# Rescheduling of the next image's group-norm statistics steps inside the attention loop, with new waits around the PSUM bank they share

A Trainium2 kernel in raw Bass, reviewed for correctness before it was run.

## The reference

~~~python
import numpy as np
import jax
import jax.numpy as jnp
def _softmax(x, axis=-1):
    return jax.nn.softmax(x, axis=axis)
def _gelu(x):
    return jax.nn.gelu(x, approximate=True)
def _silu(x):
    return jax.nn.silu(x)
def _sigmoid(x):
    return jax.nn.sigmoid(x)
def _layernorm(x, axis=-1, eps=1e-5):
    m = jnp.mean(x, axis=axis, keepdims=True)
    v = jnp.var(x, axis=axis, keepdims=True)
    return (x - m) / jnp.sqrt(v + eps)
def _scatter_add(tgt, idx, src, axis=0):
    return tgt.at[idx].add(src)
def _segment_sum(src, seg, n):
    return jax.ops.segment_sum(src, seg, n)
kernel_name = 'mk_conv_seq_d2_conv_nchw128_4f1c5e'
def setup_inputs(seed: int = 0):
    np.random.seed(seed)
    _w = jnp.asarray
    def _rec_inputs():
        import jax
        import jax.numpy as jnp
        _gk = jax.random.key(seed)
        x = -0.0005207 + 1.001 * jax.random.normal(jax.random.fold_in(_gk, 1), (4, 128, 64, 64), jnp.float32)
        return x
    x = _rec_inputs()
    def _L0_conv_setup():
        import jax, jax.numpy as jnp
        import numpy as np
        NUM_GROUPS = 32
        EPS = 1e-05
        def group_norm(x, w, b):
            B, C, H, W = x.shape
            xg = x.reshape(B, NUM_GROUPS, -1)
            mean = jnp.mean(xg, axis=-1, keepdims=True)
            var = jnp.var(xg, axis=-1, keepdims=True)
            h = ((xg - mean) * jax.lax.rsqrt(var + EPS)).reshape(B, C, H, W)
            return h * w[None, :, None, None] + b[None, :, None, None]
        key = jax.random.key(seed)
        ks = jax.random.split(key, 3)
        B, C, H, W = (4, 128, 64, 64)
        x = jax.random.normal(ks[0], (B, C, H, W), dtype=jnp.float32)
        norm_w = jnp.ones((C,), jnp.float32)
        norm_b = jnp.zeros((C,), jnp.float32)
        qkv_w = jax.random.normal(ks[1], (3 * C, C), dtype=jnp.float32) * C ** (-0.5)
        qkv_b = jnp.zeros((3 * C,), jnp.float32)
        proj_w = jax.random.normal(ks[2], (C, C), dtype=jnp.float32) * C ** (-0.5)
        proj_b = jnp.zeros((C,), jnp.float32)
        return {'x': x, 'norm_w': norm_w, 'norm_b': norm_b, 'qkv_w': qkv_w, 'qkv_b': qkv_b, 'proj_w': proj_w, 'proj_b': proj_b}
    _L0_conv_all = _L0_conv_setup()
    _L0_conv_in = {k: v for k, v in _L0_conv_all.items() if k in ('norm_w', 'norm_b', 'qkv_w', 'qkv_b', 'proj_w', 'proj_b', )}
    del _L0_conv_all
    def _L1_conv_setup():
        import jax, jax.numpy as jnp
        import numpy as np
        def conv2d(x, w, stride=1, padding=1):
            return jax.lax.conv_general_dilated(x, w, (stride, stride), [(padding, padding)] * 2, dimension_numbers=('NCHW', 'OIHW', 'NCHW'))
        def batchnorm(x, g, b, eps=1e-05):
            m = x.mean(axis=(0, 2, 3), keepdims=True)
            v = x.var(axis=(0, 2, 3), keepdims=True)
            return g[None, :, None, None] * (x - m) * jax.lax.rsqrt(v + eps) + b[None, :, None, None]
        def deform_conv(x, offset, w):
            B, C, H, W = x.shape
            N = 9
            xp = jnp.pad(x, ((0, 0), (0, 0), (1, 1), (1, 1)))
            Hp, Wp = (H + 2, W + 2)
            dn = jnp.arange(-1, 2, dtype=x.dtype)
            pn_x = jnp.repeat(dn, 3)
            pn_y = jnp.tile(dn, 3)
            off = offset.transpose(0, 2, 3, 1)
            px = jnp.arange(1, H + 1, dtype=x.dtype)[None, :, None, None] + pn_x + off[..., :N]
            py = jnp.arange(1, W + 1, dtype=x.dtype)[None, None, :, None] + pn_y + off[..., N:]
            px = jnp.clip(px, 0, Hp - 1)
            py = jnp.clip(py, 0, Wp - 1)
            fx = jnp.floor(jax.lax.stop_gradient(px))
            fy = jnp.floor(jax.lax.stop_gradient(py))
            x0 = jnp.clip(fx, 0, Hp - 1)
            x1 = jnp.clip(fx + 1, 0, Hp - 1)
            y0 = jnp.clip(fy, 0, Wp - 1)
            y1 = jnp.clip(fy + 1, 0, Wp - 1)
            xf = xp.reshape(B, C, Hp * Wp)
            def gather(ix, iy):
                idx = (ix * Wp + iy).astype(jnp.int32).reshape(B, 1, -1)
                return jnp.take_along_axis(xf, idx, axis=2).reshape(B, C, H, W, N)
            g_lt = ((1 + (x0 - px)) * (1 + (y0 - py)))[:, None]
            g_rb = ((1 - (x1 - px)) * (1 - (y1 - py)))[:, None]
            g_lb = ((1 + (x0 - px)) * (1 - (y1 - py)))[:, None]
            g_rt = ((1 - (x1 - px)) * (1 + (y0 - py)))[:, None]
            xo = g_lt * gather(x0, y0) + g_rb * gather(x1, y1) + g_lb * gather(x0, y1) + g_rt * gather(x1, y0)
            xo = xo.reshape(B, C, H, W, 3, 3).transpose(0, 1, 2, 4, 3, 5).reshape(B, C, H * 3, W * 3)
            return jax.lax.conv_general_dilated(xo, w, (3, 3), 'VALID', dimension_numbers=('NCHW', 'OIHW', 'NCHW'))
        key = jax.random.key(seed)
        ks = jax.random.split(key, 4)
        B, Cin, P, H, W = (16, 128, 128, 56, 56)
        return {'x': jax.random.normal(ks[0], (B, Cin, H, W), jnp.float32), 'w1': jax.random.normal(ks[1], (P, Cin, 3, 3), jnp.float32) * 0.05, 'g1': jnp.ones((P,), jnp.float32), 'b1': jnp.zeros((P,), jnp.float32), 'w_off': jax.random.normal(ks[2], (18, P, 3, 3), jnp.float32) * 0.01, 'b_off': jnp.zeros((18,), jnp.float32), 'w2': jax.random.normal(ks[3], (P, P, 3, 3), jnp.float32) * 0.05, 'g2': jnp.ones((P,), jnp.float32), 'b2': jnp.zeros((P,), jnp.float32)}
    _L1_conv_all = _L1_conv_setup()
    _L1_conv_in = {k: v for k, v in _L1_conv_all.items() if k in ('w1', 'g1', 'b1', 'w_off', 'b_off', 'w2', 'g2', 'b2', )}
    del _L1_conv_all
    return {
        "x": x,
        "L0_conv_norm_w": _L0_conv_in["norm_w"],
        "L0_conv_norm_b": _L0_conv_in["norm_b"],
        "L0_conv_qkv_w": _L0_conv_in["qkv_w"],
        "L0_conv_qkv_b": _L0_conv_in["qkv_b"],
        "L0_conv_proj_w": _L0_conv_in["proj_w"],
        "L0_conv_proj_b": _L0_conv_in["proj_b"],
        "L1_conv_w1": _L1_conv_in["w1"],
        "L1_conv_g1": _L1_conv_in["g1"],
        "L1_conv_b1": _L1_conv_in["b1"],
        "L1_conv_w_off": _L1_conv_in["w_off"],
        "L1_conv_b_off": _L1_conv_in["b_off"],
        "L1_conv_w2": _L1_conv_in["w2"],
        "L1_conv_g2": _L1_conv_in["g2"],
        "L1_conv_b2": _L1_conv_in["b2"],
    }
def reference(x, L0_conv_norm_w, L0_conv_norm_b, L0_conv_qkv_w, L0_conv_qkv_b, L0_conv_proj_w, L0_conv_proj_b, L1_conv_w1, L1_conv_g1, L1_conv_b1, L1_conv_w_off, L1_conv_b_off, L1_conv_w2, L1_conv_g2, L1_conv_b2):
    import jax
    import jax.numpy as jnp
    def _L0_conv_ref(x, norm_w, norm_b, qkv_w, qkv_b, proj_w, proj_b):
        import jax, jax.numpy as jnp
        import numpy as np
        NUM_GROUPS = 32
        EPS = 1e-05
        def group_norm(x, w, b):
            B, C, H, W = x.shape
            xg = x.reshape(B, NUM_GROUPS, -1)
            mean = jnp.mean(xg, axis=-1, keepdims=True)
            var = jnp.var(xg, axis=-1, keepdims=True)
            h = ((xg - mean) * jax.lax.rsqrt(var + EPS)).reshape(B, C, H, W)
            return h * w[None, :, None, None] + b[None, :, None, None]
        B, C, H, W = x.shape
        N = H * W
        scale = C ** (-0.5)
        h = group_norm(x, norm_w, norm_b)
        qkv = jnp.einsum('bchw,dc->bdhw', h, qkv_w) + qkv_b[None, :, None, None]
        q, k, v = jnp.split(qkv.reshape(B, 3 * C, N), 3, axis=1)
        attn = jax.nn.softmax(jnp.einsum('bcn,bcm->bnm', q, k) * scale, axis=-1)
        out = jnp.einsum('bnm,bcm->bcn', attn, v).reshape(B, C, H, W)
        out = jnp.einsum('bchw,dc->bdhw', out, proj_w) + proj_b[None, :, None, None]
        return x + out
    def _L1_conv_ref(x, w1, g1, b1, w_off, b_off, w2, g2, b2):
        import jax, jax.numpy as jnp
        import numpy as np
        def conv2d(x, w, stride=1, padding=1):
            return jax.lax.conv_general_dilated(x, w, (stride, stride), [(padding, padding)] * 2, dimension_numbers=('NCHW', 'OIHW', 'NCHW'))
        def batchnorm(x, g, b, eps=1e-05):
            m = x.mean(axis=(0, 2, 3), keepdims=True)
            v = x.var(axis=(0, 2, 3), keepdims=True)
            return g[None, :, None, None] * (x - m) * jax.lax.rsqrt(v + eps) + b[None, :, None, None]
        def deform_conv(x, offset, w):
            B, C, H, W = x.shape
            N = 9
            xp = jnp.pad(x, ((0, 0), (0, 0), (1, 1), (1, 1)))
            Hp, Wp = (H + 2, W + 2)
            dn = jnp.arange(-1, 2, dtype=x.dtype)
            pn_x = jnp.repeat(dn, 3)
            pn_y = jnp.tile(dn, 3)
            off = offset.transpose(0, 2, 3, 1)
            px = jnp.arange(1, H + 1, dtype=x.dtype)[None, :, None, None] + pn_x + off[..., :N]
            py = jnp.arange(1, W + 1, dtype=x.dtype)[None, None, :, None] + pn_y + off[..., N:]
            px = jnp.clip(px, 0, Hp - 1)
            py = jnp.clip(py, 0, Wp - 1)
            fx = jnp.floor(jax.lax.stop_gradient(px))
            fy = jnp.floor(jax.lax.stop_gradient(py))
            x0 = jnp.clip(fx, 0, Hp - 1)
            x1 = jnp.clip(fx + 1, 0, Hp - 1)
            y0 = jnp.clip(fy, 0, Wp - 1)
            y1 = jnp.clip(fy + 1, 0, Wp - 1)
            xf = xp.reshape(B, C, Hp * Wp)
            def gather(ix, iy):
                idx = (ix * Wp + iy).astype(jnp.int32).reshape(B, 1, -1)
                return jnp.take_along_axis(xf, idx, axis=2).reshape(B, C, H, W, N)
            g_lt = ((1 + (x0 - px)) * (1 + (y0 - py)))[:, None]
            g_rb = ((1 - (x1 - px)) * (1 - (y1 - py)))[:, None]
            g_lb = ((1 + (x0 - px)) * (1 - (y1 - py)))[:, None]
            g_rt = ((1 - (x1 - px)) * (1 + (y0 - py)))[:, None]
            xo = g_lt * gather(x0, y0) + g_rb * gather(x1, y1) + g_lb * gather(x0, y1) + g_rt * gather(x1, y0)
            xo = xo.reshape(B, C, H, W, 3, 3).transpose(0, 1, 2, 4, 3, 5).reshape(B, C, H * 3, W * 3)
            return jax.lax.conv_general_dilated(xo, w, (3, 3), 'VALID', dimension_numbers=('NCHW', 'OIHW', 'NCHW'))
        out = jax.nn.relu(batchnorm(conv2d(x, w1), g1, b1))
        offsets = conv2d(out, w_off) + b_off[None, :, None, None]
        out = batchnorm(deform_conv(out, offsets, w2), g2, b2)
        return jax.nn.relu(out + x)
    def _gn(v, G=32, eps=1e-5):
        B_, C_, H_, W_ = v.shape
        g = v.reshape(B_, G, C_ // G, H_, W_)
        m = jnp.mean(g, axis=(2, 3, 4), keepdims=True)
        s = jnp.var(g, axis=(2, 3, 4), keepdims=True)
        return ((g - m) / jnp.sqrt(s + eps)).reshape(v.shape)
    def _ln_c(v, eps=1e-6):
        m = jnp.mean(v, axis=1, keepdims=True)
        s = jnp.var(v, axis=1, keepdims=True)
        return (v - m) / jnp.sqrt(s + eps)
    def _ln_t(v, eps=1e-5):
        m = jnp.mean(v, axis=-1, keepdims=True)
        s = jnp.var(v, axis=-1, keepdims=True)
        return (v - m) / jnp.sqrt(s + eps)
    def _to_tokens(v):
        B_, C_, H_, W_ = v.shape
        return v.reshape(B_, C_, H_ * W_).transpose(0, 2, 1)
    def _from_tokens(t, like):
        B_, C_, H_, W_ = like.shape
        return t.transpose(0, 2, 1).reshape(B_, C_, H_, W_)
    x = _L0_conv_ref(x, L0_conv_norm_w, L0_conv_norm_b, L0_conv_qkv_w, L0_conv_qkv_b, L0_conv_proj_w, L0_conv_proj_b)
    x = _L1_conv_ref(x, L1_conv_w1, L1_conv_g1, L1_conv_b1, L1_conv_w_off, L1_conv_b_off, L1_conv_w2, L1_conv_g2, L1_conv_b2)
    return x
_drawn_inputs = setup_inputs
def setup_inputs(seed=0):
    import zlib
    import numpy as np
    out = dict(_drawn_inputs(seed))
    spreads = {'L0_conv_norm_w': (1.0, 0.2),
     'L0_conv_norm_b': (0.0, 0.1),
     'L0_conv_qkv_b': (0.0, 0.1),
     'L0_conv_proj_b': (0.0, 0.1),
     'L1_conv_g1': (1.0, 0.2),
     'L1_conv_b1': (0.0, 0.1),
     'L1_conv_b_off': (0.0, 0.1),
     'L1_conv_g2': (1.0, 0.2),
     'L1_conv_b2': (0.0, 0.1)}
    factors = {}
    for name, (base, spread) in spreads.items():
        noise = np.random.default_rng([zlib.crc32(name.encode()), seed]).standard_normal(out[name].shape)
        drawn = base * np.exp(spread * noise) if base else spread * noise
        out[name] = jnp.asarray(drawn.astype(out[name].dtype))
    for name, factor in factors.items():
        out[name] = (out[name] * factor).astype(out[name].dtype)
    return out
~~~

## The kernel before

This version failed with a data race:

~~~text
PsumBankConflict: PSUM bank conflict (core 0): PE WRITE(psum) and the earlier Activation READ(psum) both use PSUM bank 4, partitions 0-31, and nothing orders them: the earlier instruction is Activation instruction #65 and engine PE is only synchronized with Activation instructions through #64. Two engines may not access one 2048-byte PSUM bank within the same 32-partition quadrant at the same time, reads included and whether or not their bytes overlap (here partitions 0-127 on Activation and 0-127 on PE): the bank is one single-ported RAM per partition and the hardware does not arbitrate. On trn2 the NEFF runs to completion and NRT reports TRAINIUM_NC_ERROR_TYPE_PSUM_COLLISION (NRT_EXEC_COMPLETED_WITH_ERR, code 1004), a colliding read can return corrupted data and a colliding Activation or DVE write is mostly dropped; measured for every pairing of a PE write, an Activation read or write and a DVE read or write in one block, clean across quadrants and across banks. Order the two with a semaphore wait, or put them on different banks. (neuron-cc's scheduler fences such pairs, in a pass concourse does not run; Tile serializes the accesses to each PSUM bank.)
Prior Instruction I-6470 : ACT Activation wait:S[values]>=R[Activation_tmp_6407] out=[dt.float16@probsT_hi_set:[[2048, 128], [1, 512]]] in=[dt.float32@psum_set+2048:[[4096, 128], [1, 512]], 0, 1, 0] func=ActivationFunctionType.Copy  update:S[probsT_hi_ready]++1
[cut]
~~~

Parts that the change does not touch are left out, as marked.

~~~python
import math
import concourse.bass as bass
from concourse import mybir
from contextlib import ExitStack
F32 = mybir.dt.float32
F16 = mybir.dt.float16
I32 = mybir.dt.int32
ALU = mybir.AluOpType
ACT = mybir.ActivationFunctionType
AX = mybir.AxisListType
B, C, HH, WW = 4, 128, 64, 64
N = HH * WW
NG_SIZE = C // 32
EPS = 1e-5
NCH = N // 512
QT = N // 128
CH = 1024
CPT = N // CH
CPI = QT * CPT
VW = 132
EARLY = 8
PSHIFT = 14.0 * math.log(2.0)
TAPS = 9
NOFF = 2 * TAPS
OPEN = 64
TW = 4
GROUPS = B * N // 128
GPI = N // 128
HALF = 16
NHALF = GROUPS // HALF
WR = TW + 2 + 2 * 2
WC = 12
KW = WR * WC
REACH = 2.0
SY = 2 * 6 + 1
SX = 2 * 5 + 1
PASSES = SY * SX
SLOTS = WW // TW + 2
PITCH = TW * SLOTS
GUARD = 64
IMG_ROWS = HH + 2
ROWS = 448
ZREP = ROWS * PITCH * 2 * C // (128 * 768)
NBUF = 4
SECT = ((0, 3), (3, 3), (6, 2))
W_QKV, W_PROJ = 0, 3 * C
W_1 = W_PROJ + C
W_2 = W_1 + TAPS * C
W_OFF = W_2 + TAPS * C
W_MM = W_OFF + TAPS * NOFF
V_NW, V_NB, V_BQ, V_BK, V_BV, V_BP, V_G1, V_B1, V_G2, V_B2 = range(W_MM, W_MM + 10)
W_BOFF = W_MM + 10
W_ALL = W_BOFF + NOFF
K_ID, K_GRP, K_JR = 0, 128, 256
K_JC = K_JR + TAPS * WR
K_LO = K_JC + TAPS * WC
K_SH = K_LO + GPI * NOFF
K_CA = K_SH + 2 * (PASSES + PASSES // 2)
K_CB = K_CA + 6
K_ALL = K_CB + 6
GN_STEPS = 9
L1_VAR1, L1_AB1, L1_MAX, L1_FLAG, L1_VAR2, L1_AB2 = 2, 5, 6, 9, 11, 14
FIN = 5
def build(nc, x, weights, consts, out):
    x1_dram = nc.dram_tensor("x1_scratch", [B, C, N], F32, kind="Internal").ap()
    xt_dram = nc.dram_tensor("xt_scratch", [ROWS * PITCH, 2 * C], F16, kind="Internal").ap()
    out = out.rearrange("b c h w -> b c (h w)")
    x = x.rearrange("b c h w -> b c (h w)")
    ctx = ExitStack()
    with ctx:
        def sem(name):
            return ctx.enter_context(nc.semaphore(name))
        def sb_in(scope, name, shape, dt):
            return scope.enter_context(nc.sbuf_tensor(name, shape, dt))
        WF = sb_in(ctx, "weights_f32", [128, W_ALL], F32)
        WH = sb_in(ctx, "weights_hi", [128, W_MM], F16)
        WL = sb_in(ctx, "weights_lo", [128, W_MM], F16)
        CN = sb_in(ctx, "constants", [128, K_ALL], F32)
        OW1 = sb_in(ctx, "offset_w_hi_lo", [128, TAPS, 2 * NOFF], F16)
        OW2 = sb_in(ctx, "offset_w_hi_zero", [128, TAPS, 2 * NOFF], F16)
        SM = sb_in(ctx, "small", [128, 64], F32)
        ZT = sb_in(ctx, "zeros_f16", [128, 768], F16)
        CNT = sb_in(ctx, "pass_counts", [1, 6], I32)
        HIGH = sb_in(ctx, "offset_high", [128, GPI, NOFF], F32)
        ident = CN[:, K_ID:K_ID + 128]
        l0 = ExitStack()
        XIN = sb_in(l0, "x_image", [128, N], F32)
# ... lines 88 to 95 left out
        P = sb_in(l0, "probs", [128, CPT, CH], F32)
# ... lines 97 to 102 left out
        ACC = sb_in(l0, "values_sum", [128, 2, VW], F32)
        ON = sb_in(l0, "attn_rows", [128, 2, 128], F32)
        RC = sb_in(l0, "sum_inverse", [128, 2, 1], F32)
        XR = sb_in(l0, "x_residual", [128, 2, 128], F32)
        XO = sb_in(l0, "x1_out", [128, 2, 128], F32)
        NM = sb_in(l0, "neg_max", [128, 2, CPT], F32)
        GATE = sb_in(l0, "pool_gate", [128, 1], F32)
        NB = sb_in(l0, "exp_bias", [128, 2, CPT], F32)
        NMF = sb_in(l0, "neg_max_row", [128, 2, 1], F32)
        AL = sb_in(l0, "chunk_factor", [128, 2, CPT], F32)
# ... lines 113 to 115 left out
        Y = sb_in(l1, "y1_then_z", [128, B, N], F32)
        OFF = sb_in(l1, "offsets", [128, B * 32, NOFF], F32)
        BS = sb_in(l1, "bn_stats", [128, B * NCH, 6], F32)
        XS = sb_in(l1, "xt_stage", [128, 2, 4, 2 * C], F16)
        l1a = ExitStack()
        XC = sb_in(l1a, "x1_rows", [128, 4, 512], F32)
        PDh = sb_in(l1a, "padded_hi", [128, HH + 2, WW + 2], F16)
        PDl = sb_in(l1a, "padded_lo", [128, HH + 2, WW + 2], F16)
        HT = sb_in(l1a, "h1_rows", [128, 4, 512], F32)
        OE = sb_in(l1a, "offset_rows", [128, 2, 512], F32)
        OR = sb_in(l1a, "offset_parts", [128, B * 32, 2 * NOFF], F32)
        l1a.close()
        l1b = ExitStack()
        XW = sb_in(l1b, "xt_windows", [128, NBUF, WW // TW, 2 * C], F16)
        HX = sb_in(l1b, "row_hats", [128, 2, HALF, TAPS, WR], F32)
        HY = sb_in(l1b, "col_hats", [128, 2, HALF, TAPS, WC], F32)
        SS = sb_in(l1b, "interp", [128, 2, TAPS, KW], F32)
# ... lines 133 to 138 left out
        FX = sb_in(l1c, "final", [128, 4 * B, N // 4], F32)
        l1c.close()
        l1.close()
        PS = ctx.enter_context(nc.psum_tensor("psum", [128, 8, 512], F32))
# ... lines 143 to 160 left out
        names = dict(
            gn="gn_steps", gp="gn_product", rs="gn_rstd", h32="h_affine", hh="h_hi_ready", hl="h_lo_ready",
            qkv="qkv_product", evh="qkv_hi_ready", evl="qkv_lo_ready",
            S="scores", mx="chunk_max", nb="exp_bias_ready", exp="chunk_exp", nm="row_max", al="factor_ready", ph="probs_hi_ready", pl="probs_lo_ready",
            T="probs_transposed", hi="probsT_hi_ready", lo="probsT_lo_ready",
            av="values", oc="values_added", rc="sum_inverse_ready", on="attn_rows_ready", ft="attn_transposed", x1="x1_ready",
            chi="rows_hi_ready", clo="rows_lo_ready", cv="conv1", ye="y1_ready", bs="y1_stats",
            hA="h1_ready", hp="h1_split", of="offset_conv", oe="offset_rows_ready", ot="offset_transposed",
# ... lines 169 to 182 left out
        def _(sp):
# ... lines 184 to 187 left out
            for b in range(B):
                for t in range(QT):
                    T_ = b * QT + t
                    for j in range(CPT):
                        U = b * CPI + t * CPT + j
# ... lines 193 to 196 left out
                        sp.dma_start_transpose(PDTl[:, j, :, :], PHl[:, j, :]).then_inc(s_tr[j], 16)
                        if t == 0 and j == 3 and b + 1 < B:
                            sp.wait_ge(s["hl"], (b + 1) * NCH + OPEN)
                            sp.dma_start(XIN[:, :], x[b + 1]).then_inc(s_x, 16)
                        if j == 0:
                            sp.wait_ge(s["x1"], T_ - 1 + OPEN)
                            sp.dma_start(XR[:, t % 2, :], x[b, :, 128 * t:128 * t + 128]).then_inc(s_xr[t % 2], 16)
                        if j == 3 and t >= 2:
                            sp.wait_ge(s["x1"], T_ - 1 + OPEN)
                            sp.dma_start(x1_dram[b, :, 128 * t - 256:128 * t - 128], XO[:, t % 2, :]).then_inc(s_xo[t % 2], 16)
                for t in (QT - 2, QT - 1):
                    sp.wait_ge(s["x1"], b * QT + t + 1 + OPEN)
                    sp.dma_start(x1_dram[b, :, 128 * t:128 * t + 128], XO[:, t % 2, :]).then_inc(s_xo[t % 2], 16)
            for par in range(2):
                sp.wait_ge(s_xo[par], B * QT // 2 * 16 + OPEN)
            sp.wait_ge(s_pz, 1)
            zeros = xt_dram.rearrange("(p a b) c -> p a (b c)", p=128, b=3)
# ... lines 214 to 256 left out
        def _(po):
# ... lines 258 to 267 left out
            po.wait_ge(s_pz, 5)
            after(po, "gn", 6)
            po.tensor_tensor(SM[:, 8:9], SM[:, 7:8], SM[:, 0:1], ALU.pow).then_inc(s["rs"], 1)
            def unit(b, t, par, j, scores, late2, late4, final):
                if scores:
                    U = b * CPI + t * CPT + j
                    after(po, "exp", U + 1)
                    po.wait_ge(s_tr[j], (b * QT + t) * 32 + OPEN)
                    po.tensor_tensor(GATE[:, 0:1], SM[:, 0:1], SM[:, 1:2], ALU.mult)
                    po.tensor_scalar(PHh[:, j, :], P[:, j, 0:512], 1.0, None, ALU.mult).then_inc(s["ph"], 1)
                    after(po, "ph", U + 1)
                    po.tensor_tensor(PHl[:, j, :], P[:, j, 0:512], PHh[:, j, :], ALU.subtract).then_inc(s["pl"], 1)
            def rstd(b):
                after(po, "gn", b * GN_STEPS + 6)
                po.tensor_tensor(SM[:, 8:9], SM[:, 7:8], SM[:, 0:1], ALU.pow).then_inc(s["rs"], 1)
            with po.Fori(0, B - 1) as b:
                schedule(po, b, unit, next_norm(True, rstd=lambda: rstd(b + 1)))
            schedule(po, B - 1, unit, next_norm(False))
            after(po, "x1", B * QT)
            po.memset(OE[:, :, :], 0.0)
            for t in (PDh, PDl):
# ... lines 289 to 318 left out
            with po.Fori(0, npass) as n:
                def half_image(h, hb, last):
                    hid = n * NHALF + h
                    after(po, "hx", hid * 2 + 2)
                    for g in range(HALF):
                        interp(hid * HALF + g, hb, g)
                        if not last and g in (5, 8):
                            distances(hid + 1, (h + 1) * HALF, 1 - hb, int(g == 8))
                for w in range(2):
# ... lines 328 to 336 left out
        def _(act):
# ... lines 338 to 340 left out
            def unit(b, t, par, j, scores, late2, late4, final):
                U = b * CPI + t * CPT + j
                T_ = b * QT + t
                if final and j == 0:
                    after(act, "rc", T_ - 1)
                    after(act, "ft", T_ - 3)
                    act.activation(ON[:, par, :], ACC[:, par, 0:128], ACT.Copy, scale=RC[:, par, :]).then_inc(s["on"], 1)
                if late2:
                    after(act, "T", U - 1)
                    after(act, "av", U - 5)
                    act.activation(PTh[:, (j + 2) % 4, :, :].rearrange("p m q -> p (m q)"), PS[:, 4 + j % 2, :],
                                   ACT.Copy).then_inc(s["hi"], 1)
                if scores:
                    after(act, "nb", U + 1)
# ... lines 355 to 362 left out
            def h_hi(b, c):
                if c == 0:
                    after(act, "qkv", b * (3 * NCH))
                after(act, "h32", b * NCH + (c + 1))
                act.activation(HNh[:, 512 * c:512 * c + 512], XIN[:, 512 * c:512 * c + 512], ACT.Copy).then_inc(s["hh"], 1)
            for c in range(NCH):
                h_hi(0, c)
            def image(b, more):
                after(act, "av", b * CPI)
                for u in range(3 * NCH):
                    c, kind = divmod(u, 3)
                    after(act, "qkv", b * (3 * NCH) + (u + 1))
                    if kind == 2:
                        act.activation(Vh[:, 4 * c:4 * c + 4, 0:128], PS[:, u % 8, :].rearrange("p (m o) -> p m o", m=4), ACT.Copy).then_inc(s["evh"], 1)
                    else:
                        dst = (Qh, Kh)[kind][:, 512 * c:512 * c + 512]
                        bias = SM[:, 2:3] if kind == 0 else vec(V_BK)
                        act.activation(dst, PS[:, u % 8, :], ACT.Identity, bias=bias).then_inc(s["evh"], 1)
                schedule(act, b, unit, next_norm(more, hi=lambda c: h_hi(b + 1, c)))
            with act.Fori(0, B - 1) as b:
                image(b, True)
            image(B - 1, False)
            after(act, "x1", B * QT)
            act.wait_ge(s_pz, 7)
            def conv1_out(m, bank):
                after(act, "cv", m + 1)
                act.activation(Y[:, :, :].rearrange("p b n -> p (b n)")[:, bass.ds(m * 512, 512)], PS[:, bank, :],
                               ACT.Copy).then_inc(s["ye"], 1)
            def conv1_image(b, first):
                for rb in range(NCH):
                    act.wait_ge(s_xc[rb % 4], (b * 2 + (rb // 4 + 1)) * 16)
                    after(act, "cv", b * NCH + (min(rb + 2, NCH) - NCH))
                    act.activation(PDh[:, 1 + 8 * rb:9 + 8 * rb, 1:WW + 1],
                                   XC[:, rb % 4, :].rearrange("p (r w) -> p r w", w=WW), ACT.Copy).then_inc(s["chi"], 1)
                    if rb >= 2 or not first:
                        conv1_out(b * NCH + (rb - 2), (rb - 2) % 4)
            conv1_image(0, True)
# ... lines 400 to 419 left out
            def offset_pixels(m, par):
                after(act, "ot", m + 1)
                src = PS[:, 2 + par, :].rearrange("p (t k) -> p t k", t=4)[:, :, 0:2 * NOFF]
                act.activation(OR[:, bass.ds(m * 4, 4), :], src, ACT.Copy).then_inc(s["ocp"], 1)
            def offset_image(b, rbs, first):
                for rb in rbs:
                    n = b * NCH + rb
                    if rb < NCH:
# ... lines 428 to 430 left out
                        act.activation(HT[:, rb % 4, :], ys, ACT.Relu, scale=SM[:, 13:14], bias=SM[:, 15:16]).then_inc(s["hA"], 1)
                    if rb < NCH + 2 and (rb >= 2 or not first):
                        h1_staged(n - 2, rb % 2)
                    if rb < NCH + 3 and (rb >= 3 or not first):
                        offset_rows(n - 3, (rb + 1) % 2)
                    if rb >= 4 or not first:
                        offset_pixels(n - 4, rb % 2)
            offset_image(0, range(NCH), True)
# ... lines 439 to 460 left out
            with act.Fori(0, npass) as n:
                def hats(hid, hb, step):
# ... lines 463 to 467 left out
                    else:
                        after(act, "hb", hid * 2 + (step - 1))
                        act.activation(dst, dst, ACT.Relu, scale=-1.0, bias=1.0).then_inc(s["hx"], 1)
                def half_image(h, hb, first, last):
                    hid = n * NHALF + h
                    for g in range(HALF):
                        q = hid * HALF + g
                        for i in range(3):
                            interp_hi(q, g, i)
                        if not last and g in (10, 11, 12, 13):
                            hats(hid + 1, 1 - hb, g - 10)
                        if g or not first:
                            for i in range(3):
                                sampled(q - 1, (g + 1) % 2, i)
# ... lines 482 to 497 left out
        def _(ve):
# ... lines 499 to 523 left out
            def unit(b, t, par, j, scores, late2, late4, final):
                U = b * CPI + t * CPT + j
                T_ = b * QT + t
# ... lines 527 to 534 left out
                if late2:
                    after(ve, "hi", U - 1)
                    k = (j + 2) % 4
                    ve.tensor_tensor(PTl[:, k, :, :].rearrange("p m q -> p (m q)"), PS[:, 4 + j % 2, :],
                                     PTh[:, k, :, :].rearrange("p m q -> p (m q)"), ALU.subtract).then_inc(s["lo"], 1)
                if late4:
                    values_add(b, U - 4, T_ - 1, 1 - par, j)
                if final and j == 1:
                    x1_out(T_ - 2, b, t, par)
            def values_add(b, U, T_, par, j):
# ... lines 545 to 557 left out
            def x1_out(T_, b, t, par):
# ... lines 559 to 562 left out
                ve.scalar_tensor_tensor(XO[:, par, :], PS[:, 4, 0:128], SM[:, 3:4], XR[:, par, :],
                                        ALU.add, ALU.add).then_inc(s["x1"], 1)
            def gn_stats(b, c):
                if c == 0:
                    ve.wait_ge(s_x, b * 16 + 16)
                ins = ve.bn_stats(ST6[:, c, :], XIN[:, 512 * c:512 * c + 512])
                if c == NCH - 1:
                    ins.then_inc(s["gn"], 1)
            def gn_channel(b):
                g0 = b * GN_STEPS
                after(ve, "gn", g0 + 1)
                ve.tensor_copy(SM[:, 40:41], ST6[:, NCH - 1, 1:2])
                ve.bn_aggr(SM[:, 4:6], ST6[:, :, :].rearrange("p a b -> p (a b)")).then_inc(s["gn"], 1)
                after(ve, "gn", g0 + 2)
                ve.scalar_tensor_tensor(SM[:, 5:6], SM[:, 4:5], SM[:, 4:5], SM[:, 5:6], ALU.mult, ALU.add).then_inc(s["gn"], 1)
            def gn_group(b, gbank):
                g0 = b * GN_STEPS
                after(ve, "gp", b + 1)
                ve.tensor_copy(SM[:, 9:11], PS[:, gbank, 0:2]).then_inc(s["gn"], 1)
                after(ve, "gn", g0 + 4)
                ve.scalar_tensor_tensor(SM[:, 6:7], SM[:, 9:10], SM[:, 9:10], SM[:, 10:11], ALU.mult, ALU.subtract).then_inc(s["gn"], 1)
                after(ve, "gn", g0 + 5)
                ve.tensor_scalar(SM[:, 7:8], SM[:, 6:7], -1.0, EPS, ALU.mult, ALU.add).then_inc(s["gn"], 1)
            def gn_affine(b):
                g0 = b * GN_STEPS
                after(ve, "rs", b + 1)
                ve.tensor_tensor(SM[:, 16:17], SM[:, 8:9], vec(V_NW), ALU.mult).then_inc(s["gn"], 1)
                after(ve, "gn", g0 + 7)
                ve.tensor_tensor(SM[:, 17:18], SM[:, 9:10], SM[:, 16:17], ALU.mult).then_inc(s["gn"], 1)
                after(ve, "gn", g0 + 8)
                ve.tensor_tensor(SM[:, 18:19], vec(V_NB), SM[:, 17:18], ALU.subtract).then_inc(s["gn"], 1)
                after(ve, "gn", g0 + 9)
            def h_affine(b, c):
                xc = XIN[:, 512 * c:512 * c + 512]
                ve.tensor_scalar(xc, xc, SM[:, 16:17], SM[:, 18:19], ALU.mult, ALU.add).then_inc(s["h32"], 1)
            def h_lo(b, c):
                after(ve, "hh", b * NCH + (c + 1))
# ... lines 600 to 611 left out
            def image(b, more):
                for u in range(3 * NCH):
                    c, kind = divmod(u, 3)
                    sl = slice(512 * c, 512 * c + 512)
                    after(ve, "evh", b * (3 * NCH) + (u + 1))
# ... lines 617 to 619 left out
                    else:
                        hi, lo = ((Qh, Ql), (Kh, Kl))[kind]
                        bias = SM[:, 2:3] if kind == 0 else vec(V_BK)
                        ve.scalar_tensor_tensor(lo[:, sl], PS[:, u % 8, :], bias, hi[:, sl], ALU.add, ALU.subtract).then_inc(s["evl"], 1)
                schedule(ve, b, unit, next_norm(more, stats=lambda c: gn_stats(b + 1, c), channel=lambda: gn_channel(b + 1),
                                                group=lambda: gn_group(b + 1, 4), affine=lambda: gn_affine(b + 1),
                                                h32=lambda c: h_affine(b + 1, c), lo=lambda c: h_lo(b + 1, c)))
            with ve.Fori(0, B - 1) as b:
                image(b, True)
            image(B - 1, False)
            ve.wait_ge(s_pz, 7)
            def conv1_stats(m, bank):
                after(ve, "ye", m + 1)
                bs = BS[:, bass.ds(m, 1), :].rearrange("p a n -> p (a n)")
                ve.bn_stats(bs, PS[:, bank, :]).then_inc(s["bs"], 1)
            def conv1_image(b, first):
                for rb in range(NCH):
                    after(ve, "chi", b * NCH + (rb + 1))
                    w = (slice(None), slice(1 + 8 * rb, 9 + 8 * rb), slice(1, WW + 1))
                    ve.tensor_tensor(PDl[w], XC[:, rb % 4, :].rearrange("p (r w) -> p r w", w=WW), PDh[w],
                                     ALU.subtract).then_inc(s["clo"], 1)
                    if rb >= 2 or not first:
                        conv1_stats(b * NCH + (rb - 2), (rb - 2) % 4)
            conv1_image(0, True)
# ... lines 644 to 663 left out
            def offset_finish(b):
# ... lines 665 to 677 left out
                ve.tensor_reduce(SM[:, bass.ds(b + 48, 1)], od, AX.XY, ALU.max, apply_absolute_value=True).then_inc(s["fin"], 1)
            def h1_split(b, rbs, first):
                for rb in rbs:
                    n = b * NCH + rb
                    if rb < NCH:
# ... lines 683 to 688 left out
                        ve.tensor_tensor(PDl[w], ht, PDh[w], ALU.subtract).then_inc(s["hp"], 1)
                    if rb >= 2 or not first:
                        after(ve, "xth", n - 1)
                        src = PS[:, 4 + rb % 2, :].rearrange("p (t c) -> p t c", c=C)
                        xs = XS[:, rb % 2, :, :]
                        ve.tensor_tensor(xs[:, :, C:2 * C], src, xs[:, :, 0:C], ALU.subtract).then_inc(s["xe"], 1)
                    if rb == 5 and not first:
                        offset_finish(b - 1)
            h1_split(0, range(NCH), True)
# ... lines 698 to 712 left out
            def interp_lo(q, g, i):
                after(ve, "th", q * 3 + (i + 1))
                src = PS[0:KW, i, 0:384].rearrange("p (k t x) -> p k t x", k=3, t=8)
                hi = STh[0:KW, g % 2, :, 3 * i:3 * i + 3, :].rearrange("p t k x -> p k t x")
                lo = STl[0:KW, g % 2, :, 3 * i:3 * i + 3, :].rearrange("p t k x -> p k t x")
                ve.tensor_tensor(lo, src, hi, ALU.subtract).then_inc(s["tl"], 1)
            def sampled_lo(q, g, i):
                t0, nt = SECT[i]
                after(ve, "xh", q * 3 + (i + 1))
                src = PS[:, 3 + i, 0:144 * nt].rearrange("p (t k x) -> p t k x", t=nt, k=TAPS)
                hi = SOh[:, g % 2, :, 16 * t0:16 * (t0 + nt)].rearrange("p k (t x) -> p t k x", x=16)
                lo = SOl[:, g % 2, :, 16 * t0:16 * (t0 + nt)].rearrange("p k (t x) -> p t k x", x=16)
                ve.tensor_tensor(lo, src, hi, ALU.subtract).then_inc(s["xl"], 1)
            def z_add(q, h, g):
                after(ve, "c2", q + 1)
# ... lines 728 to 731 left out
            with ve.Fori(0, npass) as n:
                def z_stats(h, c):
                    after(ve, "z", n * GROUPS + h * HALF + (4 * c + 4))
                    bs = BS[:, bass.ds(h * 4 + c, 1), :].rearrange("p a n -> p (a n)")
                    ve.bn_stats(bs, yflat[:, bass.ds(h * (HALF * 128) + c * 512, 512)]).then_inc(s["bs"], 1)
                def half_image(h, gs, first):
                    q0 = n * GROUPS + h * HALF
                    for g in gs:
# ... lines 740 to 742 left out
                        if 3 <= g < HALF + 3:
                            z_add(q0 + (g - 3), h, g - 3)
                        elif g < 3 and not first:
                            z_add(q0 + (g - 3), h - 1, g - 3 + HALF)
                        if g <= HALF and (g or not first):
                            for i in range(3):
                                sampled_lo(q0 + (g - 1), (g + 1) % 2, i)
                        if g >= 4 and g % 4 == 3:
                            z_stats(h, g // 4 - 1)
                        elif g == 3 and not first:
                            z_stats(h - 1, 3)
                half_image(0, range(HALF), True)
# ... lines 755 to 766 left out
        def _(pe):
# ... lines 768 to 773 left out
            pe.wait_ge(s_k, 16)
            pe.matmul(PS[:, 7, 0:1], WF[:, W_PROJ:W_PROJ + C], vec(V_BV), start=True, stop=True).then_inc(s_bp, 1)
            pe.matmul(PS[:, 6, 0:C], WF[:, 2 * C:3 * C], WF[:, W_PROJ:W_PROJ + C], start=True, stop=True).then_inc(s_bp, 1)
            pe.wait_ge(s_ws, 1)
            def scores_of(U, t, j):
                after(pe, "exp", U - 1)
                qs = bass.ds(t * 128, 128)
                for e in range(2):
                    ks = slice(CH * j + 512 * e, CH * j + 512 * e + 512)
                    last = three(PS[:, 2 * (j % 2) + e, :], Qh[:, qs], Ql[:, qs], Kh[:, ks], Kl[:, ks], True, True)
                last.then_inc(s["S"], 1)
            def transposes(U, j, bank):
                after(pe, "exp", U + 1)
                after(pe, "lo", U - 1)
                for m in range(4):
                    last = pe.transpose(PS[:, bank, 128 * m:128 * m + 128], P[:, j, 512 + 128 * m:512 + 128 * m + 128], ident)
                last.then_inc(s["T"], 1)
            def values(U, T_, j):
                pe.wait_ge(s_tr[j], T_ * 32 + (32 + OPEN))
                after(pe, "oc", U - 1)
                for m in range(8):
                    if m == 4:
                        after(pe, "lo", U + 1)
                    th, tl = (PDTh, PDTl) if m < 4 else (PTh, PTl)
                    th, tl = th[:, j, m % 4, :], tl[:, j, m % 4, :]
                    v = 8 * j + m
                    dst = PS[:, 6 + j % 2, 0:129]
                    pe.matmul(dst, th, Vh[:, v, 0:129], start=m == 0, stop=False)
                    pe.matmul(dst[:, 0:128], th, Vl[:, v, :], start=False, stop=False)
                    last = pe.matmul(dst, tl, Vh[:, v, 0:129], start=False, stop=m == 7)
                last.then_inc(s["av"], 1)
            def unit(b, t, par, j, scores, late2, late4, final):
                U = b * CPI + t * CPT + j
                T_ = b * QT + t
                if scores:
                    scores_of(U, t, j)
                if late2:
                    if j == 2:
                        after(pe, "x1", T_ - 1)
                    transposes(U - 2, (j + 2) % 4, 4 + j % 2)
                if late4:
                    values(U - 4, T_ - 1, j)
                if final and j == 1:
                    after(pe, "on", T_ - 1)
                    after(pe, "lo", U - 2)
                    pe.transpose(PS[:, 4, 0:128], ON[:, par, :], ident).then_inc(s["ft"], 1)
            def group_means(b, bank):
                after(pe, "gn", b * GN_STEPS + 3)
                pe.matmul(PS[:, bank, 0:2], CN[:, K_GRP:K_GRP + 128], SM[:, 4:6], start=True, stop=True).then_inc(s["gp"], 1)
            def next_means(b):
                after(pe, "x1", b * QT - (QT - 1))
                group_means(b, 4)
            group_means(0, 0)
            def image(b, more):
                after(pe, "gn", b * GN_STEPS + 4)
                for u in range(3 * NCH):
                    c, kind = divmod(u, 3)
                    if u == 0:
                        after(pe, "exp", b * CPI)
                    if u == 4:
                        after(pe, "x1", b * QT)
                    if kind == 0:
                        after(pe, "hl", b * NCH + (c + 1))
                    if u >= 8:
                        after(pe, "evl", b * (3 * NCH) + (u - 7))
                    cs = slice(512 * c, 512 * c + 512)
                    if kind < 2:
                        w = slice(kind * C, kind * C + C)
                        last = three(PS[:, u % 8, :], WH[:, w], WL[:, w], HNh[:, cs], HNl[:, cs], True, True)
                    else:
                        w = slice(2 * C, 3 * C)
                        for i in range(4):
                            m = slice(512 * c + 128 * i, 512 * c + 128 * i + 128)
                            last = three(PS[:, u % 8, 128 * i:128 * i + 128], HNh[:, m], HNl[:, m], WH[:, w], WL[:, w], True, True)
                    last.then_inc(s["qkv"], 1)
                after(pe, "evl", (b + 1) * (3 * NCH))
                schedule(pe, b, unit, next_norm(more, means=lambda: next_means(b + 1)))
            with pe.Fori(0, B - 1) as b:
                image(b, True)
            image(B - 1, False)
            after(pe, "x1", B * QT)
            with pe.Fori(0, B) as b:
                for rb in range(NCH):
                    after(pe, "clo", b * NCH + min(rb + 2, NCH))
                    after(pe, "ye", b * NCH + (rb - 3))
                    after(pe, "bs", b * NCH + (rb - 3))
                    for k in range(TAPS):
                        dx, dy = divmod(k, 3)
                        w = slice(W_1 + k * C, W_1 + k * C + C)
                        win = (slice(None), slice(8 * rb + dx, 8 * rb + dx + 8), slice(dy, dy + WW))
                        last = three(PS[:, rb % 4, :].rearrange("p (r w) -> p r w", w=WW), WH[:, w], WL[:, w], PDh[win], PDl[win], k == 0, k == TAPS - 1)
                    last.then_inc(s["cv"], 1)
            after(pe, "ye", B * NCH)
            after(pe, "bs", B * NCH)
            def offset_image(b, rbs, first):
                for rb in rbs:
                    n = b * NCH + rb
                    if rb < NCH:
                        after(pe, "hA", n + 1)
                        after(pe, "xe", n - 1)
                        for t in range(4):
                            tt = slice(128 * t, 128 * t + 128)
                            last = pe.transpose(PS[:, 4 + rb % 2, tt], HT[:, rb % 4, tt], ident)
# ... lines 877 to 880 left out
                        for k in range(TAPS):
                            dx, dy = divmod(k, 3)
                            win = (slice(None), slice(8 * rb + dx, 8 * rb + dx + 8), slice(dy, dy + WW))
                            pe.matmul(dst, OW1[:, k, :], PDh[win], start=k == 0, stop=False)
                            last = pe.matmul(dst, OW2[:, k, :], PDl[win], start=False, stop=k == TAPS - 1)
                        last.then_inc(s["of"], 1)
                    if rb >= 2 or not first:
                        after(pe, "oe", n - 1)
                        after(pe, "ocp", n - 3)
# ... lines 890 to 905 left out
                    after(pe, "tl", q * 3 + (i - 2))
                    for k in range(3):
                        last = pe.transpose(PS[0:KW, i, 128 * k:128 * k + 128], SS[:, g % 2, 3 * i + k, :], ident)
                    last.then_inc(s["tt"], 1)
            def sample(q, g, i):
                t0, nt = SECT[i]
                if i == 0:
                    after(pe, "tl", q * 3 + 3)
                after(pe, "xl", q * 3 + (i - 2))
                for t in range(t0, t0 + nt):
                    xw = XW[0:KW, (g // 2) % NBUF, 8 * (g % 2) + t, :]
                    sh = STh[0:KW, g % 2, t, :, :].rearrange("p k x -> p (k x)")
                    sl = STl[0:KW, g % 2, t, :, :].rearrange("p k x -> p (k x)")
                    last = three(PS[:, 3 + i, 144 * (t - t0):144 * (t - t0) + 144], xw[:, 0:C], xw[:, C:2 * C], sh, sl, True, True)
                last.then_inc(s["mm"], 1)
            def conv2(q, g, dx):
                if dx == 0:
                    after(pe, "xl", q * 3 + 3)
                    after(pe, "z", q - 1)
                for k in range(3 * dx, 3 * dx + 3):
                    w = slice(W_2 + k * C, W_2 + k * C + C)
                    last = three(PS[:, 6 + g % 2, 0:128], WH[:, w], WL[:, w], SOh[:, g % 2, k, :], SOl[:, g % 2, k, :], k == 0, k == TAPS - 1)
                if dx == 2:
                    last.then_inc(s["c2"], 1)
            with pe.Fori(0, npass) as n:
                def half_image(h, gs, first):
                    hid = n * NHALF + h
                    for g in gs:
                        q = hid * HALF + g
                        if g < HALF:
                            interp_transposes(q, g)
                        for i in range(3):
                            if g <= HALF and (g or not first):
                                p = (g - 1) % HALF
                                if i == 0 and p % 2 == 0:
                                    pe.wait_ge(s_ld[(p // 2) % NBUF], (hid * 2 + ((g - 1) // 8 + 1)) * 48)
                                sample(q - 1, p, i)
                            if g >= 2 or not first:
                                conv2(q - 2, g % 2, i)
                half_image(0, range(HALF), True)
                with pe.Fori(1, NHALF) as h:
                    half_image(h, range(HALF), False)
                half_image(NHALF - 1, range(HALF, HALF + 2), False)
def next_norm(more, **steps):
    def at(t, j):
        if not more:
            return
        k = t * CPT + j
        if 4 <= k < 4 + NCH and "stats" in steps:
            steps["stats"](k - 4)
        when = {4 + NCH: "channel", 7 + NCH: "means", 8 + NCH: "group", 9 + NCH: "rstd"}
        if when.get(k) in steps:
            steps[when[k]]()
        if k == 10 + NCH and "affine" in steps:
            steps["affine"]()
        for name, first in (("h32", 11), ("hi", 12), ("lo", 12)):
            c, odd = divmod(k - NCH - first, 1)
            if 0 <= c < NCH and name in steps:
                steps[name](c)
    return at
def schedule(eng, b, unit, extra):
    def tile(t, par, static):
        for j in range(CPT):
            n = None if static is None else static * CPT + j
            scores = n is None or n < CPI
            late2 = n is None or 0 <= n - 2 < CPI
            late4 = n is None or 0 <= n - 4 < CPI
            final = static is None or 2 <= static < QT + 2
            if scores or late2 or late4 or (final and j < 2):
                unit(b, t, par, j, scores, late2, late4, final)
            if static is not None:
                extra(static, j)
    for t in range(EARLY):
        tile(t, t % 2, t)
    with eng.Fori(EARLY // 2, QT // 2) as i:
        for par in range(2):
            tile(i * 2 + par, par, None)
    for t in (QT, QT + 1):
        tile(t, t % 2, t)
def kernel(**inputs):
    import numpy as np
    import concourse.bacc as bacc
    from concourse.bass_utils import run_bass_kernel_spmd as run
    a = {k: np.asarray(v) for k, v in inputs.items()}
    def taps(w):
        return w.reshape(w.shape[0], C, TAPS).transpose(1, 2, 0).reshape(C, -1)
    cols = [a["L0_conv_norm_w"], a["L0_conv_norm_b"], *a["L0_conv_qkv_b"].reshape(3, C), a["L0_conv_proj_b"],
            a["L1_conv_g1"], a["L1_conv_b1"], a["L1_conv_g2"], a["L1_conv_b2"]]
    weights = np.concatenate(
        [a["L0_conv_qkv_w"][0:2 * C].T, a["L0_conv_qkv_w"][2 * C:3 * C], a["L0_conv_proj_w"].T, taps(a["L1_conv_w1"]), taps(a["L1_conv_w2"]), taps(a["L1_conv_w_off"]),
         np.stack(cols, axis=1), np.broadcast_to(a["L1_conv_b_off"][None, :], (C, NOFF))], axis=1)
    p = np.arange(128)
    consts = np.zeros((128, K_ALL), np.float32)
    consts[:, K_ID:K_ID + 128] = np.eye(128)
    consts[:, K_GRP:K_GRP + 128] = (p[:, None] // NG_SIZE == p[None, :] // NG_SIZE) / NG_SIZE
    t, r, c = p // 16, p // TW % TW, p % TW
    dx, dy = np.arange(TAPS) // 3, np.arange(TAPS) % 3
    jr = np.arange(WR)[None, None, :] - r[:, None, None] - dx[None, :, None] - 2
    jc = np.arange(WC)[None, None, :] - c[:, None, None] - dy[None, :, None] - 3
    consts[:, K_JR:K_JC] = jr.reshape(128, -1)
    consts[:, K_JC:K_LO] = jc.reshape(128, -1)
    q = np.arange(GPI)[None, :, None]
    row = TW * (q // 2) + r[:, None, None] + dx[None, None, :] - 1
    col = 32 * (q % 2) + (TW * t + c)[:, None, None] + dy[None, None, :] - 1
    consts[:, K_LO:K_SH] = -1.0 - np.concatenate([row, col], axis=2).reshape(128, -1)
    shifts = [(WR * (i - SY // 2), WC * (j - SX // 2)) for i in range(SY) for j in range(SX)]
    consts[:, K_SH:K_SH + 2 * PASSES] = np.array(shifts).reshape(1, -1)
# ... lines 1013 to 1016 left out
    aps = {k: nc.dram_tensor(k, v.shape, F32, kind="ExternalInput").ap() for k, v in arrays.items()}
    out = nc.dram_tensor("out", (B, C, HH, WW), F32, kind="ExternalOutput").ap()
# ... lines 1019 to 1022 left out
~~~

## The change

While one image runs its attention steps, the group-norm statistics of the next image are computed in the gaps, and the group-mean matmul borrows PSUM bank 4 from the probability transposes. The change moves that matmul to step 17, an odd step whose transposes go to bank 5. It waits for the `lo` count that says the last bank 4 transposes have been read by both ScalarE and VectorE. TensorE then waits until VectorE has copied the means out, so the next transposes into bank 4 find it free.

~~~diff
--- before.py
+++ after.py
@@ -18,8 +18,9 @@
 CPT = N // CH
 CPI = QT * CPT
 VW = 132
 EARLY = 8
+MEANS = 17
 PSHIFT = 14.0 * math.log(2.0)
 TAPS = 9
 NOFF = 2 * TAPS
 OPEN = 64
@@ -820,10 +821,11 @@
             def group_means(b, bank):
                 after(pe, "gn", b * GN_STEPS + 3)
                 pe.matmul(PS[:, bank, 0:2], CN[:, K_GRP:K_GRP + 128], SM[:, 4:6], start=True, stop=True).then_inc(s["gp"], 1)
             def next_means(b):
-                after(pe, "x1", b * QT - (QT - 1))
+                after(pe, "lo", (b - 1) * CPI + (MEANS - 2))
                 group_means(b, 4)
+                after(pe, "gn", b * GN_STEPS + 4)
             group_means(0, 0)
             def image(b, more):
                 after(pe, "gn", b * GN_STEPS + 4)
                 for u in range(3 * NCH):
@@ -952,15 +954,16 @@
             return
         k = t * CPT + j
         if 4 <= k < 4 + NCH and "stats" in steps:
             steps["stats"](k - 4)
-        when = {4 + NCH: "channel", 7 + NCH: "means", 8 + NCH: "group", 9 + NCH: "rstd"}
+        when = {MEANS - 1: "channel", MEANS: "means"}
         if when.get(k) in steps:
             steps[when[k]]()
-        if k == 10 + NCH and "affine" in steps:
-            steps["affine"]()
-        for name, first in (("h32", 11), ("hi", 12), ("lo", 12)):
-            c, odd = divmod(k - NCH - first, 1)
+        for name, at_step in (("group", MEANS), ("rstd", MEANS), ("affine", MEANS + 1)):
+            if k == at_step and name in steps:
+                steps[name]()
+        for name, first in (("h32", MEANS + 2), ("hi", MEANS + 3), ("lo", MEANS + 3)):
+            c = k - first
             if 0 <= c < NCH and name in steps:
                 steps[name](c)
     return at
 def schedule(eng, b, unit, extra):
~~~

## The check

The check is the build for the chip, then a run in the instruction-level simulator with its race detector on. The run must end, and the outputs must be finite and agree with the reference within bounds. The ways it can end:

A. it passes
B. a data race: two accesses to the same memory (SBUF, PSUM or DRAM) that nothing orders, a PSUM bank conflict among them
C. a semaphore race: a wait that different increments can meet, or an increment or clear that is not ordered with a wait and can change what the wait sees
D. deadlock or hang: instructions wait on each other for ever, whether the build finds the cycle, the simulator stops, or the run times out
E. NaN or inf turns up in an output or on the way
F. wrong values: finite, but they differ from the reference by more than the check allows
G. a read of memory that was never written or still holds another tile's data, or an access out of bounds
H. the build refuses the kernel: no space, an operand or instruction that the hardware rules do not allow, or a check of the builder such as low-precision accumulation
I. the chip stops the program with an error

## The review, before the run

Constants: `CPT` = 4, `QT` = 32, `CPI` = 128, `NCH` = 8, `MEANS` = 17. Static tiles 0 to 7 cover steps k = 0 to 31, so every norm step lies in the unrolled part. `schedule` calls `unit(...)` first and `extra(static, j)` after it.

**The reported conflict.** At k = 16, j = 0, the transposes of unit 14 go to bank 4. ScalarE copies them (`hi` = 15) and VectorE subtracts (`lo` = 15) after waiting on `hi`. `after(pe, "lo", (b - 1) * CPI + (MEANS - 2))` asks for 15, so it covers the VectorE read directly and the ScalarE read through it. At k = 17 the transposes and their readers use bank 5. That conflict is closed.

**The other user of bank 4.** Step 17 is t = 4, j = 1, and `final` holds for 2 <= static. In that same step TensorE's unit ends with `pe.transpose(PS[:, 4, 0:128], ON[:, par, :], ident).then_inc(s["ft"], 1)`. Its reader is VectorE's `x1_out`, which takes `PS[:, 4, 0:128]` and increments `x1`. `extra` then runs `next_means`, which writes `PS[:, 4, 0:2]`.

In image 0, TensorE waits on the following between the `ft` transpose and the mean matmul:
- `lo` >= 15, which the `ft` branch has already waited for with `after(pe, "lo", U - 2)`.
- `gn` >= 12, which `gn_channel` reaches in VectorE's step 16, before `x1_out` in VectorE's step 17.

Neither covers the read. The needed value is `x1` >= 3. TensorE last saw `x1` >= 2, at k = 14 through `if j == 2: after(pe, "x1", T_ - 1)`, and the next such wait is at k = 18. The deleted `x1` wait asked only for 1, but at k = 15 the wait at k = 14 had already covered the tile.

VectorE starts its read after `ft`, and TensorE may issue the matmul straight after `ft`. A TensorE write and a VectorE read of one bank, on all four quadrants, are unordered. The Trainium skill's PSUM page calls this a `PSUM_COLLISION` whether or not the bytes overlap. Here columns 0 and 1 do overlap, so the residual could also pick up group means. Whichever access comes first in the simulator, the other is not ordered with it. The new `after(pe, "gn", b * GN_STEPS + 4)` comes after the matmul and cannot help.

This place deserves the least trust. Either a wait for `x1` >= (b - 1) * QT + 3 before the matmul, or a step without a final transpose, is needed.

**Checked and found safe:**
- Mean copy against later transposes: `gn` >= b*9 + 4 is posted by the copy of `PS[:, gbank, 0:2]`, and TensorE waits for it before k = 18.
- `gn` counts: stats 1, channel 2 and 3, group 4 to 6, affine 7 to 9, which matches `GN_STEPS` = 9. VectorE alone makes these increments.
- Deadlock at k = 17: TensorE waits for VectorE's group copy. VectorE first needs scores of unit 17, transposes of unit 15, values of unit 13 and `ft`, all issued by TensorE before the means. The visible waits form no cycle.
- Pool's `rstd` at step 17 waits on `gn` 6 and VectorE's affine at 18 waits on `rs`. Each comes after its producer.
- `h32`, `hi` and `lo` start at 19, 20 and 20 as before, and end by 27, inside the static tiles.
- `SM[:, 4:6]` is complete at `gn` 3 before TensorE reads it. The copy into `SM[:, 9:11]` follows `gp`.
- Stats at k = 4 to 11 end before channel at 16, and `c = k - first` reproduces the old index.
- Shapes, dtypes, allocations and arithmetic are unchanged.

Chances: A 4%, B 90%, C 1%, D 2%, E 0.5%, F 1.5%, G 0.5%, H 0.4%, I 0.1%.

Forecast: B

## The result

The version failed with a data race.

~~~text
PsumBankConflict: PSUM bank conflict (core 0): DVE READ(psum) and the earlier PE WRITE(psum) both use PSUM bank 4, partitions 0-31, and nothing orders them: the earlier instruction is PE instruction #659 and engine DVE is only synchronized with PE instructions through #658. Two engines may not access one 2048-byte PSUM bank within the same 32-partition quadrant at the same time, reads included and whether or not their bytes overlap (here partitions 0-127 on PE and 0-127 on DVE): the bank is one single-ported RAM per partition and the hardware does not arbitrate. On trn2 the NEFF runs to completion and NRT reports TRAINIUM_NC_ERROR_TYPE_PSUM_COLLISION (NRT_EXEC_COMPLETED_WITH_ERR, code 1004), a colliding read can return corrupted data and a colliding Activation or DVE write is mostly dropped; measured for every pairing of a PE write, an Activation read or write and a DVE read or write in one block, clean across quadrants and across banks. Order the two with a semaphore wait, or put them on different banks. (neuron-cc's scheduler fences such pairs, in a pass concourse does not run; Tile serializes the accesses to each PSUM bank.)
Prior Instruction I-13787 :  PE Matmult wait:S[gn_steps]>=R[PE_tmp_13784] out=[dt.float32@psum_set+2048:[[4096, 128], [1, 2]]] in=[dt.float32@small_set+4:[[64, 128], [1, 2]], dt.float32@constants_set+128:[[1470, 128], [1, 128]]] start_tensor_calc=True stop_tensor_calc=True tile_size=(128, 128) tile_position=(0, 0)  update:S[gn_product]++1
Current Instruction I-10329 : DVE TensorScalarPtr wait:S[x1_stored0]>=R[DVE_tmp_10326] out=[dt.float32@x1_out_set:[[256, 128], [1, 128]]] in=[dt.float32@psum_set+2048:[[4096, 128], [1, 128]], dt.float32@small_set+3:[[64, 128], [1, 1]], dt.float32@x_residual_set:[[256, 128], [1, 128]]] op0=AluOpType.add reverse0=False op1=AluOpType.add reverse1=False apply_transpose=False is_tensor_scalar_addr=False is_scalar_tensor_tensor=True is_tensor_tensor_scan=False negate_second_output=False  update:S[x1_ready]++1
~~~

## The repair

A later version passed the same check. Against the failing version:

~~~diff
--- before.py
+++ after.py
@@ -810,25 +810,26 @@
                     scores_of(U, t, j)
                 if late2:
                     if j == 2:
                         after(pe, "x1", T_ - 1)
                     transposes(U - 2, (j + 2) % 4, 4 + j % 2)
                 if late4:
                     values(U - 4, T_ - 1, j)
                 if final and j == 1:
                     after(pe, "on", T_ - 1)
-                    after(pe, "lo", U - 2)
+                    if late4:
+                        after(pe, "lo", U - 2)
                     pe.transpose(PS[:, 4, 0:128], ON[:, par, :], ident).then_inc(s["ft"], 1)
             def group_means(b, bank):
                 after(pe, "gn", b * GN_STEPS + 3)
                 pe.matmul(PS[:, bank, 0:2], CN[:, K_GRP:K_GRP + 128], SM[:, 4:6], start=True, stop=True).then_inc(s["gp"], 1)
             def next_means(b):
-                after(pe, "lo", (b - 1) * CPI + (MEANS - 2))
+                after(pe, "x1", (b - 1) * QT + MEANS // CPT - 1)
                 group_means(b, 4)
                 after(pe, "gn", b * GN_STEPS + 4)
             group_means(0, 0)
             def image(b, more):
                 after(pe, "gn", b * GN_STEPS + 4)
                 for u in range(3 * NCH):
                     c, kind = divmod(u, 3)
                     if u == 0:
                         after(pe, "exp", b * CPI)
~~~

## Which parts matter

Each of these was run through the same check:

- only the part of the repair at lines 819 to 819 (from `after(pe, "lo", U - 2)`) of the failing version: failed with a data race, as before
- only the part of the repair at lines 825 to 825 (from `after(pe, "lo", (b - 1) * CPI + (MEANS - 2))`) of the failing version: deadlocked ("DeadlockException: Deadlock detected! / simulate(): machine quiescent with 8 timeline(s) still parked — deadlock: /   core 0 I-10810: parked on SemWait { wait: SyncWait { sync_type: semaphore, id: 157, ant_name: Some("attn_transposed"), wait_mode: sem_ge_reg, wait_value: None, wait_reg: Some("DVE_tmp_10770") }, receive_overhead_ns: 11 }")

## Why

**The race.** At step 17 (t = 4, j = 1) two things on TensorE write PSUM bank 4. `unit` comes first and ends with `pe.transpose(PS[:, 4, 0:128], ON[:, par, :], ident).then_inc(s["ft"], 1)`, which VectorE reads in `x1_out`. `extra` then calls `next_means`, whose `group_means(b, 4)` writes `PS[:, 4, 0:2]`.

Between the two, TensorE waits only for `lo` and `gn`. For image 0, `lo` >= 15 was already required by `after(pe, "lo", U - 2)` before the `ft` transpose. The stats, channel step and squared mean bring `gn` to 12 by VectorE's step 16, before its `x1_out` of step 17. Both waits can therefore pass while that read is still outstanding.

The report shows this pair. The earlier access is the matmul with `wait:S[gn_steps]`, updating `S[gn_product]`. The current one is VectorE's read updating `S[x1_ready]`. Offset 2048 in fp32 elements is bank 4. The change moved the matmul from step 15, which has no final transpose, to a step that has one.

**The line that cures it.** `after(pe, "x1", (b - 1) * QT + MEANS // CPT - 1)` asks for 4 - 1 = 3 in image 0. `x1_out` runs at t = 2, 3 and 4, so the third increment comes from the very read that collided. This is a true ordering, not a silenced check. Dropping the `lo` wait there costs nothing, because the `ft` transpose has just waited for the same 15.

**The other line.** `if late4:` does nothing for the race: run alone, the version raced as before. It removes a second fault that the race hid. At t = 33, j = 1, n is 133, so `late4` is false while `final` is true. `after(pe, "lo", U - 2)` then asks for 131 in image 0, but an image has 128 units and gives 128 increments.

In TensorE's order that wait stands before image 0's last `ft` transpose, and the next image's transposes come later still. In VectorE's order, `x1_out` at the same place waits for that `ft`, and the next image's `lo` increments come later. TensorE waits for VectorE's later `lo`, and VectorE waits for TensorE's `ft`.

The run with only the `x1` wait ended so, with an instruction holding a `DVE_tmp` register parked on `attn_transposed`. The guard is a cure too. At t = 32 the same line has already waited for `lo` >= 127, which covers unit 126, the last unit in bank 4. Unit 127 goes to bank 5.

Both lines are needed. The `lo` wait also stands in the version before the change; that it would have hung there too, had no race stopped it, follows from the count but was not run.

**Not settled.** Only one of the eight parked timelines is printed, and the failing image is not named. The bodies of `after`, `values_add` and part of `x1_out` are left out. So the order between `x1_out` of t = 32 and the `ft` transpose of t = 33 rests on the passing run.

## On a chip

The race could do harm: the Trainium skill's PSUM page says a TensorE write against a VectorE read in one bank and quadrant at the same time raises `PSUM_COLLISION` and that colliding reads mostly return wrong data. Columns 0 and 1 also overlap, so by the code group means could replace attention values even if the two accesses did not coincide in time. The unreachable `lo` count would stop a chip as well, which rests on the code's arithmetic and the simulator's deadlock.

## The review in hindsight

The forecast and its cause were right. The deciding step was noting that step 17 has j = 1 with `final` true, so the `ft` transpose uses bank 4 just before the mean matmul, and then that no wait for `x1` >= 3 stands between the two. The tool names exactly that pair.

There is one real flaw. The review quoted `after(pe, "lo", U - 2)` as a wait already made at step 17, and its deadlock check was for "k = 17". It never evaluated that wait at the ends of its range. The condition `2 <= static < QT + 2` admits t = 33, where U - 2 is 131 against 128 increments per image; all of this was visible.

As a result, it did not say that the first repair it named as needed, "a wait for `x1` >= (b - 1) * QT + 3 before the matmul", is not enough by itself: the repair's line that asks for the same count deadlocked when run alone. Its alternative, a step without a final transpose, would meet the same `lo` wait by the same count; that was not run.

## What to carry to other kernels

When a step is moved in a schedule to dodge one user of a PSUM bank, list every other user of that bank at and around the new step, in each engine's code order, and check that each reader's completion is awaited, directly or through another wait. A wait whose count can be reached before that read completes does not cover it, even when it sits between the two writes. Evaluate every wait at the first and last trips where its guard is true, against the number of increments that can be posted before that wait is passed, since pipeline tails run with some stages switched off. A race that stops the run early can hide a deadlock further on.
